# A change to a kernel

A Trainium2 kernel in raw Bass. Each change is traced through the code before it is run; then its result is given, and at the end why.

## The inputs

The reference program's inputs, by name, type and shape:

~~~text
x: float32 [16, 512, 256]
adj: int32 [16, 512, 512]
L0_gnn_ln1_g: float32 [256]
L0_gnn_ln1_b: float32 [256]
L0_gnn_ln2_g: float32 [256]
L0_gnn_ln2_b: float32 [256]
L0_gnn_wq: float32 [256, 256]
L0_gnn_bq: float32 [256]
L0_gnn_wk: float32 [256, 256]
L0_gnn_bk: float32 [256]
L0_gnn_wv: float32 [256, 256]
L0_gnn_bv: float32 [256]
L0_gnn_wo: float32 [256, 256]
L0_gnn_bo: float32 [256]
L0_gnn_w1: float32 [256, 1024]
L0_gnn_b1: float32 [1024]
L0_gnn_w2: float32 [1024, 256]
L0_gnn_b2: float32 [256]
L1_gnn_Wq: float32 [256, 256]
L1_gnn_bq: float32 [256]
L1_gnn_Wk: float32 [256, 256]
L1_gnn_bk: float32 [256]
L1_gnn_Wv: float32 [256, 256]
L1_gnn_bv: float32 [256]
L1_gnn_Wo: float32 [256, 256]
L1_gnn_bo: float32 [256]
L1_gnn_gamma: float32 [256]
L1_gnn_beta: float32 [256]
L2_gnn_Wq: float32 [256, 256]
L2_gnn_Wk: float32 [256, 256]
L2_gnn_Wv: float32 [256, 256]
L2_gnn_Wo: float32 [256, 256]
L2_gnn_bo: float32 [256]
L2_gnn_gamma: float32 [256]
L2_gnn_beta: float32 [256]
L3_gnn_Wd: float32 [256, 1024]
L3_gnn_bd: float32 [256]
L3_gnn_Wri: float32 [256, 256]
L3_gnn_bri: float32 [256]
L3_gnn_Wrh: float32 [256, 256]
L3_gnn_brh: float32 [256]
L3_gnn_Wzi: float32 [256, 256]
L3_gnn_bzi: float32 [256]
L3_gnn_Wzh: float32 [256, 256]
L3_gnn_bzh: float32 [256]
L3_gnn_Wni: float32 [256, 256]
L3_gnn_bni: float32 [256]
L3_gnn_Wnh: float32 [256, 256]
L3_gnn_bnh: float32 [256]
L3_gnn_gamma: float32 [256]
L3_gnn_beta: float32 [256]
~~~

## The kernel

This version passes the check below. Parts that the changes do not touch are left out, as marked.

~~~python
from contextlib import ExitStack
import concourse.bass as bass
import numpy as np
from concourse import mybir
F32 = mybir.dt.float32
F32R = mybir.dt.float32r
BF16 = mybir.dt.bfloat16
I32 = mybir.dt.int32
ALU = mybir.AluOpType
ACT = mybir.ActivationFunctionType
P = 128
N = 512
D = 256
HEADS = 8
HD = D // HEADS
NT = N // P
CT = D // P
GROUPS = CT
GH = HEADS // GROUPS
FF = 4 * D
LABELS = 4
STREAMS = 2
# ... lines 23 to 25 left out
TILES = HEADS * NT
LAG_T = 3
LAG_V = LAG_T + 5
STEPS = TILES + LAG_V
LAG = 1
STACKED = 16 * 4
def merged(stages, lag):
    order = []
    for t in range(len(stages) + lag):
        if t < len(stages):
            order.append((stages[t], 0))
        if t >= lag:
            order.append((stages[t - lag], 1))
    return order
class Phase:
# ... lines 41 to 47 left out
    def sem(self, name):
# ... lines 49 to 51 left out
    def sems(self, name):
        return [self.sem(f"{name}{s}") for s in range(STREAMS)]
    def clear(self):
        nums = [h.num for h in self.all]
        self.nc.all_engine_barrier(sems_to_clear=range(min(nums), max(nums) + 1))
def rows(ap):
    return ap.rearrange("(t p) n -> p t n", p=P)
def product(pe, out, left, right, first, last):
    (lh, ll), (rh, rl) = left, right
    pe.matmul(out, lh, rh, start=first, stop=False)
    pe.matmul(out, ll, rh, start=False, stop=False)
    return pe.matmul(out, lh, rl, start=False, stop=last)
def load_weights(nc, ph, weights, vectors, staging):
    loaded, parts = ph.sem("weights_loaded"), ph.sem("weights_split")
    places, used = [], [0] * len(staging)
    for src, hi, lo in weights:
# ... lines 68 to 72 left out
    with nc.Block(no_gpsimd_drain=True) as block:
        @block.sync
        def _(sp):
            for (src, _, _), raw in zip(weights, places):
                sp.dma_start(raw, src.rearrange("(t p) m -> p t m", p=P)).then_inc(loaded, 16)
            for src, to in vectors:
                sp.dma_start(to, src).then_inc(loaded, 16)
            sp.wait_ge(loaded, 16 * (len(weights) + len(vectors)))
        @block.vector
        def _(dve):
            dve.wait_ge(loaded, 16 * (len(weights) + len(vectors)))
            for n, ((_, hi, lo), raw) in enumerate(zip(weights, places)):
                dve.tensor_copy(hi[:], raw).then_inc(parts, 1)
                dve.wait_ge(parts, 2 * n + 1)
                dve.tensor_tensor(lo[:], raw, hi[:].bitcast(F32), ALU.subtract).then_inc(parts, 1)
            dve.wait_ge(parts, 2 * len(weights))
def make_constants(nc, ph, power, ident, *others):
    made = ph.sem("identity_made")
# ... lines 91 to 102 left out
def encoder_phase(nc, name, x_in, adj, out, w, graphs, ffn):
    with ExitStack() as ctx:
        ph = Phase(nc, ctx, name)
# ... lines 106 to 113 left out
        bo = ph.buf("bo", [P, D])
        if ffn:
            ln1_g, ln1_b = ph.buf("ln1_g", [P, CT]), ph.buf("ln1_b", [P, CT])
            ln2_g, ln2_b = ph.buf("ln2_g", [P, CT]), ph.buf("ln2_b", [P, CT])
            b1, b2 = ph.buf("b1", [P, FF // P]), ph.buf("b2", [P, D])
        else:
            ln_g, ln_b = ph.buf("ln_g", [P, D]), ph.buf("ln_b", [P, D])
        xres = ph.bufs("xres", [P, NT, D])
        bias = ph.bufs("bias", [P, NT, N], F32 if ffn else BF16)
        norm = ph.bufs("norm", [P, NT, D])
# ... lines 124 to 126 left out
        value = ph.bufs("value", [P, NT, D])
        prob = ph.bufs("prob", [P, 4, N])
# ... lines 129 to 133 left out
        bank = [ctx.enter_context(nc.psum_tensor(f"{name}_bank{s}", [P, 4, N], F32)) for s in range(STREAMS)]
        adj_sb = [probT[s][:, 0].bitcast(I32) for s in range(STREAMS)]
# ... lines 136 to 140 left out
        hidden = stack
        load_weights(
            nc, ph, [(w[k], *split[k]) for k in split],
            [(w["bq"], bq[:]), (w["bk"], bk[:]), (w["bv"], bv[:]),
             (w["bo"].partition_broadcast(P), bo[:])]
            + ([(w["ln1_g"], ln1_g[:]), (w["ln1_b"], ln1_b[:]), (w["ln2_g"], ln2_g[:]),
                (w["ln2_b"], ln2_b[:]), (w["b1"], b1[:]), (w["b2"].partition_broadcast(P), b2[:])]
               if ffn else [(w["ln_g"].partition_broadcast(P), ln_g[:]), (w["ln_b"].partition_broadcast(P), ln_b[:])]),
            [probT[s][:].rearrange("p a t n -> p (a t n)") for s in range(STREAMS)])
        make_constants(nc, ph, power, ident)
        x_loaded, adj_loaded = ph.sems("x_loaded"), ph.sems("adj_loaded")
        bias_made = ph.sems("bias_made")
        res_made = ph.sems("res_made")
        stats_done, rstd_done, normed = ph.sems("stats_done"), ph.sems("rstd_done"), ph.sems("normed")
        turned_x, feats_hi, feats_lo = ph.sems("turned_x"), ph.sems("feats_hi"), ph.sems("feats_lo")
# ... lines 156 to 158 left out
        scores, biased, probs, turned = ph.sems("scores"), ph.sems("biased"), ph.sems("probs"), ph.sems("turned")
        copied_dve, copied_act = ph.sems("copied_dve"), ph.sems("copied_act")
        mixed, mix_raw, inverse, spread = ph.sems("mixed"), ph.sems("mix_raw"), ph.sems("inverse"), ph.sems("spread")
        mix_scaled, mix_hi, mix_lo = ph.sems("mix_scaled"), ph.sems("mix_hi"), ph.sems("mix_lo")
        projected, x1_made = ph.sems("projected"), ph.sems("x1_made")
# ... lines 164 to 173 stand in the diff
            if i >= 1:
                eng.wait_ge(copied_act[s], (i + 1) // 2)
# ... lines 176 to 182 stand in the diff
                    def stack_head(s, h):
                        src = parts[s][HD * h:HD * (h + 1)].bitcast(F32)
# ... lines 185 to 195 stand in the diff
                                stack_head(s, h)
                        elif stage in second_group:
                            h = second_group.index(stage)
                            sp.wait_ge(qk_hi[s], 4)
                            sp.wait_ge(qk_lo[s], 4)
                            sp.wait_ge(scores[s], NT * (h + 1))
# ... lines 202 to 210 stand in the diff
                        pool.wait_ge(stats_done[s], 2 * NT * (n + 1))
                        pool.tensor_scalar(veps[s][:], mean_var[s][:, :, 1], EPS, 1.0, ALU.add, ALU.mult)\
                            .then_inc(rstd_done[s], 1)
# ... lines 214 to 252 stand in the diff
                                                  src[:, t, c * P:(c + 1) * P], ident[:])
                            mm.then_inc(turned_x[s], 1)
                    def feature(s, c, lo, hi):
                        return feats[s][:, 0, c, lo:hi], feats[s][:, 1, c, lo:hi]
                    def weight(k, c, lo, hi):
                        return split[k][0][:, c, lo:hi], split[k][1][:, c, lo:hi]
                    def step(s, j):
                        if j < TILES:
# ... lines 261 to 263 left out
                            if j == 0:
                                pe.wait_ge(v_ready[s], 2)
                                pe.wait_ge(qk_hi[s], 2 * GROUPS)
                                pe.wait_ge(qk_lo[s], 2 * GROUPS)
# ... lines 268 to 274 left out
                        if 0 <= i < TILES:
# ... lines 276 to 280 left out
                            for k in range(NT):
                                mm = pe.transpose(bank[s][:, (2 * j + 1) % 3, k * P:(k + 1) * P],
                                                  prob[s][:, i % 4, k * P:(k + 1) * P], ident[:])
                            mm.then_inc(turned[s], 1)
                        i = j - LAG_V
                        if 0 <= i < TILES:
# ... lines 287 to 290 left out
                                    pe.wait_ge(mix_raw[s], 1)
                            mm = pe.matmul(bank[s][HD * (h % GH):HD * (h % GH + 1), 3],
                                           value[s][:, k, HD * h:HD * (h + 1)], probT[s][:, h % 2, k],
                                           start=k == 0, stop=k == NT - 1)
                            if k == NT - 1:
# ... lines 296 to 307 stand in the diff
                            for b, k in enumerate(("wq", "wk")):
                                for c in range(CT):
                                    mm = product(pe, bank[s][:, b], weight(k, c, g * P, (g + 1) * P),
                                                 feature(s, c, 0, N), c == 0, c == CT - 1)
                                mm.then_inc(qk_done[s], 1)
                        elif stage == "v":
                            for t in range(NT):
                                for c in range(CT):
                                    mm = product(pe, bank[s][:, 2 + t // 2, t % 2 * D:(t % 2 + 1) * D],
                                                 feature(s, c, t * P, (t + 1) * P), weight("wv", c, 0, D),
# ... lines 318 to 320 left out
                        elif stage.startswith("heads"):
                            step(s, int(stage[5:]))
                        elif stage == "mix":
                            pe.wait_ge(inverse[s], 2)
                            wait_copied(pe, s, TILES - 1)
                            for g in range(GROUPS):
# ... lines 327 to 330 left out
                        elif stage == "project":
                            pe.wait_ge(mix_raw[s], GROUPS)
                            pe.wait_ge(mix_hi[s], GROUPS)
                            pe.wait_ge(mix_lo[s], GROUPS)
                            for t in range(NT):
                                for c in range(CT):
                                    mm = product(pe, bank[s][:, 2 + t // 2, t % 2 * D:(t % 2 + 1) * D],
                                                 (mixT[s][:, 0, c, t * P:(t + 1) * P],
                                                  mixT[s][:, 1, c, t * P:(t + 1) * P]),
                                                 weight("wo", c, 0, D), c == 0, c == CT - 1)
# ... lines 341 to 360 stand in the diff
                            for t in range(NT):
                                for k in range(4):
                                    mm = product(pe, bank[s][:, 2 + t // 2, t % 2 * D:(t % 2 + 1) * D],
                                                 (hidden[s][:, 0, k, t * P:(t + 1) * P],
                                                  hidden[s][:, 1, k, t * P:(t + 1) * P]),
                                                 weight("w2", 4 * half + k, 0, D), k == 0, k == 3)
                                if t % 2:
                                    mm.then_inc(down_done[s], 1)
                @block.scalar
# ... lines 370 to 380 stand in the diff
                                    act.wait_ge(feats_full[s], CT * n + c + 1)
                                    act.activation(feats[s][:, 0, c], normT[s][:, c], ACT.Copy)\
                                        .then_inc(feats_hi[s], 1)
                                else:
                                    act.activation(feats[s][:, 0, c], bank[s][:, c], ACT.Copy)\
                                        .then_inc(feats_hi[s], 1)
                        elif stage in ("qk0", "qk1"):
                            g = int(stage[2])
                            for b, vec in enumerate((bq, bk)):
# ... lines 390 to 393 left out
                                act.activation(parts[s][:, 2 * b], bank[s][:, b], ACT.Identity,
                                               bias=vec[:, g:g + 1]).then_inc(qk_hi[s], 1)
                        elif stage.startswith("heads"):
                            j = int(stage[5:])
                            if j < TILES:
                                act.wait_ge(biased[s], j + 1)
                                act.activation(prob[s][:, j % 4], prob[s][:, j % 4], ACT.Exp,
                                               bias=low[s][:, j:j + 1], scale=-1.0,
                                               accum_out=total[s][:, j:j + 1]).then_inc(probs[s], 1)
                            i = j - LAG_T
                            if 0 <= i < TILES and i % 2:
                                act.wait_ge(turned[s], i + 1)
                                if i >= 2 * NT:
                                    act.wait_ge(mixed[s], i // NT - 1)
# ... lines 408 to 412 left out
                            if 0 <= i < TILES and i % (GH * NT) == GH * NT - 1:
                                g = i // (GH * NT)
                                act.wait_ge(mixed[s], GH * (g + 1))
                                act.activation(normT[s][:, g], bank[s][:, 3], ACT.Copy)\
                                    .then_inc(mix_raw[s], 1)
                        elif stage == "mix":
                            for copied_head in stacked:
                                act.wait_ge(copied_head[s], GROUPS * STACKED)
# ... lines 421 to 435 stand in the diff
                        for t in range(NT):
                            dve.bn_stats(stat[s][:, t], src[:, t]).then_inc(stats_done[s], 1)
                        for t in range(NT):
                            dve.wait_ge(stats_done[s], 2 * NT * n + t + 1)
                            dve.bn_aggr(mean_var[s][:, t], stat[s][:, t]).then_inc(stats_done[s], 1)
                        dve.wait_ge(rstd_done[s], 2 * n + 2)
                        for t in range(NT):
# ... lines 443 to 449 stand in the diff
                                    .then_inc(bias_made[s], 1)
                                dve.scalar_tensor_tensor(
                                    out=sq[s].rearrange("p t n -> p (t n)"),
                                    in0=adj_sb[s].rearrange("p t n -> p (t n)"), scalar=0.1 / HEAD_SCALE,
                                    in1=adj_sb[s].rearrange("p t n -> p (t n)"), op0=ALU.mult, op1=ALU.mult)\
                                    .then_inc(bias_made[s], 1)
                                dve.wait_ge(bias_made[s], 2)
                                dve.tensor_tensor(bias[s][:], bias[s][:], sq[s], ALU.add).then_inc(bias_made[s], 1)
# ... lines 458 to 468 stand in the diff
                                                  feats[s][:, 0, c].bitcast(F32), ALU.subtract)\
                                    .then_inc(feats_lo[s], 1)
                        elif stage in ("qk0", "qk1"):
                            g = int(stage[2])
                            for b, vec in enumerate((bq, bk)):
                                dve.wait_ge(qk_hi[s], 2 * g + b + 1)
                                dve.scalar_tensor_tensor(
                                    out=parts[s][:, 2 * b + 1], in0=bank[s][:, b], scalar=vec[:, g:g + 1],
# ... lines 477 to 482 stand in the diff
                                                bank[s][:, 2 + b].rearrange("p (t d) -> p t d", d=D))\
                                    .then_inc(v_ready[s], 1)
                        elif stage.startswith("heads"):
                            j = int(stage[5:])
                            if j < TILES:
                                dve.wait_ge(scores[s], j + 1)
                                if j == 0:
                                    dve.wait_ge(bias_made[s], 3 if ffn else 1)
                                if j >= 4:
                                    dve.wait_ge(turned[s], j - 3)
                                dve.tensor_tensor_reduce(
                                    prob[s][:, j % 4], bank[s][:, 2 * j % 3], bias[s][:, j % NT],
                                    -HEAD_SCALE, 3e38, ALU.add, ALU.min, low[s][:, j:j + 1])\
                                    .then_inc(biased[s], 1)
                            i = j - LAG_T
                            if 0 <= i < TILES and i % 2 == 0:
                                dve.wait_ge(turned[s], i + 1)
                                if i >= 2 * NT:
                                    dve.wait_ge(mixed[s], i // NT - 1)
# ... lines 502 to 505 left out
                        elif stage == "mix":
# ... lines 507 to 510 left out
                            dve.tensor_copy(
                                wide[s].rearrange("p q (h d) -> p q h d", d=HD),
                                total[s][:].rearrange("p (h q) -> p q h", q=NT).unsqueeze(3)
                                .to_broadcast([P, NT, HEADS, HD])).then_inc(inverse[s], 1)
                            for g in range(GROUPS):
                                dve.wait_ge(spread[s], g + 1)
                                dve.wait_ge(mix_raw[s], g + 1)
                                dve.tensor_tensor(normT[s][:, g], normT[s][:, g], bank[s][:, g], ALU.mult)\
                                    .then_inc(mix_scaled[s], 1)
                                dve.wait_ge(mix_scaled[s], 2 * g + 1)
                                dve.tensor_scalar(normT[s][:, g], normT[s][:, g], bv[:, g:g + 1], None, ALU.add)\
                                    .then_inc(mix_scaled[s], 1)
                            for g in range(GROUPS):
                                dve.wait_ge(mix_hi[s], g + 1)
                                dve.tensor_tensor(mixT[s][:, 1, g], normT[s][:, g],
                                                  mixT[s][:, 0, g].bitcast(F32), ALU.subtract)\
                                    .then_inc(mix_lo[s], 1)
                        elif stage == "project":
                            dve.wait_ge(res_made[s], 1)
                            for b in range(2):
                                dve.wait_ge(projected[s], b + 1)
                                dve.tensor_tensor(xres[s][:, 2 * b:2 * b + 2],
                                                  bank[s][:, 2 + b].rearrange("p (t d) -> p t d", d=D),
                                                  xres[s][:, 2 * b:2 * b + 2], ALU.add).then_inc(x1_made[s], 1)
                        elif stage == "norm2":
# ... lines 536 to 542 stand in the diff
                                    dve.wait_ge(normed[s], t + 1)
                                    dve.tensor_tensor(xres[s][:, t], xres[s][:, t], ln_g[:], ALU.mult)\
                                        .then_inc(gained[s], 1)
                                for t in range(NT):
# ... lines 547 to 568 stand in the diff
    with ExitStack() as ctx:
        ph = Phase(nc, ctx, name)
        raw_names = ("wq_t", "wk_t", "wv_t", "wo")
        split = {k: (ph.buf(k + "h", [P, CT, D], F32R), ph.buf(k + "l", [P, CT, D], F32R)) for k in raw_names}
        folded = {k: (ph.buf(k + "h", [P, CT, D], F32R), ph.buf(k + "l", [P, CT, D], F32R)) for k in ("qk", "vo")}
        ident, power = ph.buf("ident", [P, P]), ph.buf("power", [P, NT])
        bo, ln_g, ln_b = ph.buf("bo", [P, D]), ph.buf("ln_g", [P, CT]), ph.buf("ln_b", [P, CT])
        xres = ph.bufs("xres", [P, NT, D])
        adj_sb = ph.bufs("adj", [P, NT, N], I32)
        bias = ph.bufs("bias", [P, NT, N], BF16)
        norm = ph.bufs("norm", [P, NT, D])
        feats = ph.bufs("feats", [P, 2, CT, N], F32R)
        query = ph.bufs("query", [P, 2, CT, N], F32R)
        value = ph.bufs("value", [P, NT, D])
        prob = ph.bufs("prob", [P, NT, N])
        probT = ph.bufs("probT", [P, NT, N])
        hid_t = ph.bufs("hid_t", [P, CT, N])
# ... lines 586 to 588 left out
        bank = [ctx.enter_context(nc.psum_tensor(f"{name}_bank{s}", [P, 4, N], F32)) for s in range(STREAMS)]
        load_weights(nc, ph, [(w[k], *split[k]) for k in raw_names],
                     [(w["bo"].partition_broadcast(P), bo[:]), (w["ln_g"], ln_g[:]), (w["ln_b"], ln_b[:])],
                     [prob[s][:].rearrange("p t n -> p (t n)") for s in range(STREAMS)])
        make_constants(nc, ph, power, ident)
        multiplied, folded_hi, folded_lo = ph.sem("multiplied"), ph.sem("folded_hi"), ph.sem("folded_lo")
        with nc.Block(no_gpsimd_drain=True) as block:
# ... lines 596 to 606 left out
            def _(dve):
                for s, (k, _, _) in enumerate(pairs):
                    for i in range(CT):
# ... lines 610 to 612 left out
                        dve.tensor_tensor(folded[k][1][:, i], bank[s][:, i, 0:D],
                                          folded[k][0][:, i].bitcast(F32), ALU.subtract).then_inc(folded_lo, 1)
        x_loaded, adj_loaded, bias_made, res_made = (ph.sems(k) for k in ("x_loaded", "adj_loaded", "bias_made", "res_made"))
        turned_x, feats_hi, feats_lo = (ph.sems(k) for k in ("turned_x", "feats_hi", "feats_lo"))
        q_done, q_hi, q_lo, v_done, v_ready = (ph.sems(k) for k in ("q_done", "q_hi", "q_lo", "v_done", "v_ready"))
        scores, biased, probs, turned, copied = (ph.sems(k) for k in ("scores", "biased", "probs", "turned", "copied"))
        inverse, mixed, x1_made = (ph.sems(k) for k in ("inverse", "mixed", "x1_made"))
        stats_done, rstd_done, normed = (ph.sems(k) for k in ("stats_done", "rstd_done", "normed"))
        turned_out, out_made, stored = (ph.sems(k) for k in ("turned_out", "out_made", "stored"))
        lag_t, lag_v = 2, 3
        steps = [f"step{j}" for j in range(NT + lag_v)]
        stages = ["load", "turn", "query", "value"] + steps + ["norm", "turn_out", "store"]
        order = merged(stages, LAG)
        with nc.Fori(0, graphs // STREAMS) as pair:
            with nc.Block(no_gpsimd_drain=True) as block:
                @block.sync
                def _(sp):
                    for stage, s in order:
                        if stage == "load":
                            sp.dma_start(xres[s][:], rows(x_in[pair * STREAMS + s])).then_inc(x_loaded[s], 16)
                            sp.dma_start(adj_sb[s][:], rows(adj[pair * STREAMS + s])).then_inc(adj_loaded[s], 16)
                        elif stage == "store":
                            sp.wait_ge(out_made[s], CT)
                            sp.dma_start(out_t[pair * STREAMS + s].rearrange("(c p) n -> p c n", p=P), hid_t[s][:])\
                                .then_inc(stored[s], 16)
                    for s in range(STREAMS):
                        sp.wait_ge(stored[s], 16)
                @block.gpsimd
                def _(pool):
                    for stage, s in order:
                        if stage == "query":
                            pool.wait_ge(turned_x[s], CT)
                            pool.tensor_tensor(xres[s][:], xres[s][:],
                                               bo[:].unsqueeze(1).to_broadcast([P, NT, D]), ALU.add)\
                                .then_inc(res_made[s], 1)
# ... lines 648 to 654 left out
                def _(pe):
                    def turn(s, src, done):
                        for c in range(CT):
                            for t in range(NT):
                                mm = pe.transpose(bank[s][:, c, t * P:(t + 1) * P],
                                                  src[:, t, c * P:(c + 1) * P], ident[:])
                            mm.then_inc(done, 1)
                    for stage, s in order:
                        if stage == "turn":
                            pe.wait_ge(x_loaded[s], 16)
                            turn(s, xres[s], turned_x[s])
                        elif stage == "query":
                            pe.wait_ge(feats_hi[s], CT)
                            pe.wait_ge(feats_lo[s], CT)
# ... lines 669 to 684 left out
                        elif stage in steps:
# ... lines 686 to 709 left out
                            if 0 <= i < NT:
# ... lines 711 to 717 left out
                                mm.then_inc(mixed[s], 1)
                        elif stage == "turn_out":
                            pe.wait_ge(normed[s], NT)
                            turn(s, norm[s], turned_out[s])
                @block.scalar
                def _(act):
                    for stage, s in order:
                        if stage == "turn":
                            for c in range(CT):
                                act.wait_ge(turned_x[s], c + 1)
                                act.activation(feats[s][:, 0, c], bank[s][:, c], ACT.Copy).then_inc(feats_hi[s], 1)
# ... lines 729 to 744 left out
                        elif stage == "turn_out":
                            for c in range(CT):
                                act.wait_ge(turned_out[s], c + 1)
                                act.activation(hid_t[s][:, c], bank[s][:, c], ACT.Identity,
                                               scale=ln_g[:, c:c + 1], bias=ln_b[:, c:c + 1]).then_inc(out_made[s], 1)
                @block.vector
                def _(dve):
                    for stage, s in order:
                        if stage == "load":
                            dve.wait_ge(adj_loaded[s], 16)
                            dve.tensor_scalar(bias[s][:], adj_sb[s][:], 0.0, MASKED, ALU.is_equal, ALU.mult)\
                                .then_inc(bias_made[s], 1)
                        elif stage == "turn":
                            for c in range(CT):
                                dve.wait_ge(feats_hi[s], c + 1)
                                dve.tensor_tensor(feats[s][:, 1, c], bank[s][:, c], feats[s][:, 0, c].bitcast(F32),
                                                  ALU.subtract).then_inc(feats_lo[s], 1)
                        elif stage == "query":
                            for b in range(CT):
                                dve.wait_ge(q_hi[s], b + 1)
                                dve.tensor_tensor(query[s][:, 1, b], bank[s][:, b], query[s][:, 0, b].bitcast(F32),
                                                  ALU.subtract).then_inc(q_lo[s], 1)
# ... lines 767 to 772 left out
                        elif stage in steps:
                            j = int(stage[4:])
                            if j < NT:
                                dve.wait_ge(scores[s], j + 1)
                                if j == 0:
                                    dve.wait_ge(bias_made[s], 1)
# ... lines 779 to 782 left out
                            if 0 <= i < NT:
                                if i == 0:
# ... lines 785 to 787 left out
                                    dve.wait_ge(res_made[s], 1)
                                dve.wait_ge(mixed[s], i + 1)
# ... lines 790 to 793 left out
                        elif stage == "norm":
                            for t in range(NT):
                                dve.wait_ge(x1_made[s], t + 1)
                                dve.bn_stats(stat[s][:, t], xres[s][:, t]).then_inc(stats_done[s], 1)
# ... lines 798 to 801 left out
                            for t in range(NT):
                                dve.tensor_scalar(norm[s][:, t], xres[s][:, t], mean_var[s][:, t, 0:1],
                                                  rstd[s][:, t:t + 1], ALU.subtract, ALU.mult)\
                                    .then_inc(normed[s], 1)
            ph.clear()
def gated_phase(nc, name, hid_t, adj, out, w, graphs):
    with ExitStack() as ctx:
        ph = Phase(nc, ctx, name)
# ... lines 810 to 817 left out
        adj_sb = ph.bufs("adj", [P, NT, N], I32)
# ... lines 819 to 825 left out
        count = ph.bufs("count", [P, LABELS, NT])
        stat, mean_var = ph.bufs("stat", [P, NT, 6]), ph.bufs("mean_var", [P, NT, 2])
        veps, rstd = ph.bufs("veps", [P, NT]), ph.bufs("rstd", [P, NT])
        bank = [ctx.enter_context(nc.psum_tensor(f"{name}_bank{s}", [P, 4, N], F32)) for s in range(STREAMS)]
# ... lines 830 to 839 left out
        summed_bias = ph.sem("summed_bias")
        with nc.Block(no_gpsimd_drain=True) as block:
            @block.vector
            def _(dve):
# ... lines 844 to 846 left out
                dve.tensor_scalar(ones[:], ident[:, 0:2], 0.0, 1.0, ALU.mult, ALU.add).then_inc(summed_bias, 1)
        adj_loaded, hid_loaded, adj_cast, adj_turned, adj_ready = (
            ph.sems(k) for k in ("adj_loaded", "hid_loaded", "adj_cast", "adj_turned", "adj_ready"))
        feats_hi, feats_lo, map_done, map_hi, map_lo = (
            ph.sems(k) for k in ("feats_hi", "feats_lo", "map_done", "map_hi", "map_lo"))
# ... lines 852 to 855 left out
        new_turned, stats_done, rstd_done, normed, gained, finished, stored = (
            ph.sems(k) for k in ("new_turned", "stats_done", "rstd_done", "normed", "gained", "finished", "stored"))
        stages = ["load", "adj", "split", "map0", "label0", "label1", "map1", "label2", "label3", "turn",
                  "gates0", "gates1", "turn_new", "norm", "store"]
        order = merged(stages, LAG)
        with nc.Fori(0, graphs // STREAMS) as pair:
            with nc.Block(no_gpsimd_drain=True) as block:
                @block.sync
                def _(sp):
                    for stage, s in order:
                        if stage == "load":
                            sp.dma_start(adj_sb[s][:], rows(adj[pair * STREAMS + s])).then_inc(adj_loaded[s], 16)
                            sp.dma_start(hid[s][:], hid_t[pair * STREAMS + s].rearrange("(c p) n -> p c n", p=P))\
                                .then_inc(hid_loaded[s], 16)
                        elif stage == "store":
                            sp.wait_ge(finished[s], 1)
                            sp.dma_start(rows(out[pair * STREAMS + s]), acc[s][:]).then_inc(stored[s], 16)
                    for s in range(STREAMS):
                        sp.wait_ge(stored[s], 16)
# ... lines 875 to 898 left out
                def _(pe):
                    for stage, s in order:
# ... lines 901 to 907 left out
                        elif stage in ("map0", "map1"):
                            half = int(stage[3])
                            if half:
                                pe.wait_ge(added[s], 2 * NT)
                            else:
                                pe.wait_ge(feats_hi[s], CT)
                                pe.wait_ge(feats_lo[s], CT)
# ... lines 915 to 974 left out
                def _(act):
                    for stage, s in order:
# ... lines 977 to 981 left out
                        elif stage == "split":
                            act.wait_ge(hid_loaded[s], 16)
                            for c in range(CT):
                                act.activation(feats[s][:, 0, c], hid[s][:, c], ACT.Copy).then_inc(feats_hi[s], 1)
                        elif stage in ("map0", "map1"):
                            half = int(stage[3])
                            for t in range(NT):
                                act.wait_ge(map_done[s], NT * half + t + 1)
# ... lines 990 to 994 left out
                        elif stage in ("gates0", "gates1"):
                            b = int(stage[5])
                            for n, (to, k) in enumerate(((gate_r, "ri"), (gate_z, "zi"))):
                                act.wait_ge(gate_done[s], 4 * b + n + 1)
                                act.activation(to[s][:, b], bank[s][:, n], ACT.Sigmoid,
                                               bias=gate_bias[k][:, b:b + 1]).then_inc(gate_ready[s], 1)
# ... lines 1001 to 1003 left out
                def _(dve):
                    for stage, s in order:
# ... lines 1006 to 1013 left out
                        elif stage in ("map0", "map1"):
                            half = int(stage[3])
# ... lines 1016 to 1078 left out
def build(nc, a, out, graphs, only=None, x_in=None):
# ... lines 1080 to 1082 left out
    adj = a["adj"]
# ... lines 1084 to 1111 left out
def kernel(**inputs):
# ... lines 1113 to 1118 left out
    graphs = arrays["x"].shape[0]
# ... lines 1120 to 1123 left out
~~~

## The check

Each version is built for the chip and then run in the instruction-level simulator with its race detector on. The run must end, and the outputs must be finite and agree with the reference within bounds. A version can fail by a data race, a semaphore race, a deadlock, NaN or inf, wrong values, a read of memory that it has not written, or a refusal by the build. The simulator fills memory that was never written with NaN and refuses most reads of bytes that still belong to an earlier tile.

## Change 1, to the kernel above

~~~diff
--- before.py
+++ after.py
@@ -164,10 +164,14 @@
         hid_done, hid_gelu, hid_hi, hid_lo = ph.sems("hid_done"), ph.sems("hid_gelu"), ph.sems("hid_hi"), ph.sems("hid_lo")
         down_done, summed, stored = ph.sems("down_done"), ph.sems("summed"), ph.sems("stored")
         feats_full, gained = ph.sems("feats_full"), ph.sems("gained")
-        stages = ["load", "norm1", "turn1", "qk0", "v", "qk1"] + [f"heads{j}" for j in range(STEPS)]
-        stages += ["mix", "project", "norm2"]
-        stages += ["turn2", "ffn0", "ffn1", "store"] if ffn else ["store"]
-        order = merged(stages, LAG)
+        stages = ["qk0", "v", "qk1"] + [f"heads{j}" for j in range(STEPS)]
+        if ffn:
+            stages += ["mix", "load", "project", "norm2", "turn2", "up0", "up1", "up2", "bias", "up3", "up4",
+                       "up5", "down0", "norm1", "up6", "up7", "turn1", "down1", "store"]
+            prepare = ["load", "bias", "norm1", "turn1"]
+        else:
+            stages += ["mix", "load", "project", "turn1", "bias", "norm2", "store"]
+            prepare = ["load", "turn1", "bias"]
         second_group = [f"heads{(h + 1) * NT - 1}" for h in range(GH)]
         def wait_copied(eng, s, i):
             eng.wait_ge(copied_dve[s], i // 2 + 1)
@@ -176,7 +180,8 @@
         def out_tile(ap, i):
             h, q = divmod(i, NT)
             return ap[:, h % 2, :, q * P:(q + 1) * P]
-        with nc.Fori(0, graphs // STREAMS) as pair:
+        def emit(order, graph, following):
+            early = 0 if graph is None or not ffn else 1
             with nc.Block(no_gpsimd_drain=True) as block:
                 @block.sync
                 def _(sp):
@@ -185,11 +190,13 @@
                         for n, part in enumerate((src[:, 0::2], src[:, 0::3], src[:, 1:3], src[:, 1::2])):
                             sp.dma_start(stack[s][HD * n:HD * (n + 1), :, h].bitcast(F32), part)\
                                 .then_inc(stacked[h][s], 16)
-                    for s in range(STREAMS):
-                        sp.dma_start(xres[s][:], rows(x_in[pair * STREAMS + s])).then_inc(x_loaded[s], 16)
-                        sp.dma_start(adj_sb[s], rows(adj[pair * STREAMS + s])).then_inc(adj_loaded[s], 16)
-                    for stage, s in order:
-                        if stage == "qk0":
+                    for stage, s in order:
+                        if stage == "load":
+                            if graph is not None:
+                                sp.wait_ge(mixed[s], HEADS)
+                            sp.dma_start(value[s][:], rows(x_in[following + s])).then_inc(x_loaded[s], 16)
+                            sp.dma_start(adj_sb[s], rows(adj[following + s])).then_inc(adj_loaded[s], 16)
+                        elif stage == "qk0":
                             sp.wait_ge(qk_hi[s], 2)
                             sp.wait_ge(qk_lo[s], 2)
                             for h in range(GH):
@@ -202,9 +209,10 @@
                             stack_head(s, h)
                         elif stage == "store":
                             sp.wait_ge(summed[s], 4 if ffn else NT)
-                            sp.dma_start(rows(out[pair * STREAMS + s]), xres[s][:]).then_inc(stored[s], 16)
-                    for s in range(STREAMS):
-                        sp.wait_ge(stored[s], 16)
+                            sp.dma_start(rows(out[graph + s]), xres[s][:]).then_inc(stored[s], 16)
+                    if graph is not None:
+                        for s in range(STREAMS):
+                            sp.wait_ge(stored[s], 16)
                 @block.gpsimd
                 def _(pool):
                     def reciprocal_root(s, n):
@@ -214,39 +222,24 @@
                         pool.wait_ge(rstd_done[s], 2 * n + 1)
                         pool.tensor_tensor(rstd[s][:], veps[s][:], power[:], ALU.pow).then_inc(rstd_done[s], 1)
                     for stage, s in order:
-                        if stage == "norm1" and ffn:
-                            reciprocal_root(s, 0)
-                            pool.wait_ge(normed[s], NT)
-                            pool.tensor_tensor(xres[s][:], xres[s][:],
-                                               bo[:].unsqueeze(1).to_broadcast([P, NT, D]), ALU.add)\
-                                .then_inc(res_made[s], 1)
-                        elif stage == "turn1" and not ffn:
-                            pool.wait_ge(turned_x[s], CT)
-                            pool.tensor_tensor(xres[s][:], xres[s][:],
+                        if stage == "norm1":
+                            reciprocal_root(s, early)
+                        elif stage == "qk0":
+                            pool.tensor_tensor(xres[s][:], value[s][:],
                                                bo[:].unsqueeze(1).to_broadcast([P, NT, D]), ALU.add)\
                                 .then_inc(res_made[s], 1)
                         elif stage == "norm2":
-                            reciprocal_root(s, 1 if ffn else 0)
+                            reciprocal_root(s, 0)
                             if ffn:
-                                pool.wait_ge(normed[s], 2 * NT)
+                                pool.wait_ge(normed[s], NT)
                                 pool.tensor_tensor(xres[s][:], xres[s][:],
                                                    b2[:].unsqueeze(1).to_broadcast([P, NT, D]), ALU.add)\
                                     .then_inc(res_made[s], 1)
-                        elif stage in ("ffn0", "ffn1"):
-                            half = int(stage[3])
-                            for k in range(4):
-                                i = 4 * half + k
-                                pool.wait_ge(hid_hi[s], i + 1)
-                                if half and k == 0:
-                                    pool.wait_ge(down_done[s], 2)
-                                pool.tensor_tensor(hidden[s][:, 1, k], prob[s][:, i % 4],
-                                                   hidden[s][:, 0, k].bitcast(F32), ALU.subtract)\
-                                    .then_inc(hid_lo[s], 1)
                 @block.tensor
                 def _(pe):
-                    def turn(s, src, n, ready):
-                        for wait in ready:
-                            pe.wait_ge(*wait)
+                    def turn(s, src, ready):
+                        for sem, count in ready:
+                            pe.wait_ge(sem, count)
                         for c in range(CT):
                             for t in range(NT):
                                 mm = pe.transpose(bank[s][:, c, t * P:(t + 1) * P],
@@ -296,12 +289,12 @@
                                 mm.then_inc(mixed[s], 1)
                     for stage, s in order:
                         if stage == "turn1":
-                            turn(s, norm[s] if ffn else xres[s], 0,
-                                 [(normed[s], NT)] if ffn else [(x_loaded[s], 16)])
+                            ready = [(normed[s], NT * (early + 1))] if ffn else [(x_loaded[s], 16)]
+                            if graph is not None:
+                                ready += [(hid_gelu[s], FF // P)] if ffn else [(mix_scaled[s], 2 * GROUPS)]
+                            turn(s, norm[s] if ffn else value[s], ready)
                         elif stage in ("qk0", "qk1"):
                             g = int(stage[2])
-                            pe.wait_ge(feats_hi[s], CT)
-                            pe.wait_ge(feats_lo[s], CT)
                             if g:
                                 pe.wait_ge(qk_hi[s], 2 * g)
                                 pe.wait_ge(qk_lo[s], 2 * g)
@@ -341,20 +334,20 @@
                                 if t % 2:
                                     mm.then_inc(projected[s], 1)
                         elif stage == "turn2":
-                            turn(s, norm[s], 1, [(normed[s], 2 * NT)])
-                        elif stage in ("ffn0", "ffn1"):
-                            half = int(stage[3])
-                            if not half:
-                                pe.wait_ge(feats_hi[s], 2 * CT)
-                                pe.wait_ge(feats_lo[s], 2 * CT)
-                            for k in range(4):
-                                i = 4 * half + k
-                                if i >= 2:
-                                    pe.wait_ge(hid_gelu[s], i - 1)
-                                for c in range(CT):
-                                    mm = product(pe, bank[s][:, i % 2], weight("w1", c, i * P, (i + 1) * P),
-                                                 feature(s, c, 0, N), c == 0, c == CT - 1)
-                                mm.then_inc(hid_done[s], 1)
+                            turn(s, norm[s], [(normed[s], NT)])
+                        elif stage.startswith("up"):
+                            i = int(stage[2])
+                            if i == 0:
+                                pe.wait_ge(feats_hi[s], CT)
+                                pe.wait_ge(feats_lo[s], CT)
+                            if i >= 2:
+                                pe.wait_ge(hid_gelu[s], i - 1)
+                            for c in range(CT):
+                                mm = product(pe, bank[s][:, i % 2], weight("w1", c, i * P, (i + 1) * P),
+                                             feature(s, c, 0, N), c == 0, c == CT - 1)
+                            mm.then_inc(hid_done[s], 1)
+                        elif stage in ("down0", "down1"):
+                            half = int(stage[4])
                             pe.wait_ge(hid_lo[s], 4 * half + 4)
                             if half:
                                 pe.wait_ge(summed[s], 2)
@@ -370,11 +363,11 @@
                 def _(act):
                     for stage, s in order:
                         if stage in ("turn1", "turn2"):
-                            n = int(stage[4]) - 1
+                            n = early if stage == "turn1" else 0
                             for c in range(CT):
                                 act.wait_ge(turned_x[s], CT * n + (CT if ffn else c + 1))
                                 if ffn:
-                                    gain, off = ((ln1_g, ln1_b), (ln2_g, ln2_b))[n]
+                                    gain, off = (ln1_g, ln1_b) if stage == "turn1" else (ln2_g, ln2_b)
                                     act.activation(normT[s][:, c], bank[s][:, c], ACT.Identity,
                                                    scale=gain[:, c:c + 1], bias=off[:, c:c + 1])\
                                         .then_inc(feats_full[s], 1)
@@ -421,15 +414,13 @@
                             for g in range(GROUPS):
                                 act.wait_ge(mix_scaled[s], 2 * g + 2)
                                 act.activation(mixT[s][:, 0, g], normT[s][:, g], ACT.Copy).then_inc(mix_hi[s], 1)
-                        elif stage in ("ffn0", "ffn1"):
-                            half = int(stage[3])
-                            for k in range(4):
-                                i = 4 * half + k
-                                act.wait_ge(hid_done[s], i + 1)
-                                if half:
-                                    act.wait_ge(hid_lo[s], i - 3)
-                                act.activation(prob[s][:, i % 4], bank[s][:, i % 2], ACT.Gelu,
-                                               bias=b1[:, i:i + 1]).then_inc(hid_gelu[s], 1)
+                        elif stage.startswith("up"):
+                            i = int(stage[2])
+                            act.wait_ge(hid_done[s], i + 1)
+                            if i >= 4:
+                                act.wait_ge(hid_lo[s], i - 3)
+                            act.activation(prob[s][:, i % 4], bank[s][:, i % 2], ACT.Gelu,
+                                           bias=b1[:, i:i + 1]).then_inc(hid_gelu[s], 1)
                 @block.vector
                 def _(dve):
                     def norm_rows(s, src, to, n):
@@ -443,7 +434,7 @@
                             dve.tensor_scalar(to[:, t], src[:, t], mean_var[s][:, t, 0:1], rstd[s][:, t:t + 1],
                                               ALU.subtract, ALU.mult).then_inc(normed[s], 1)
                     for stage, s in order:
-                        if stage == "load":
+                        if stage == "bias":
                             dve.wait_ge(adj_loaded[s], 16)
                             if ffn:
                                 dve.tensor_scalar(bias[s][:], adj_sb[s], 0.0, MASKED, ALU.is_le, ALU.mult)\
@@ -458,11 +449,11 @@
                             else:
                                 dve.tensor_scalar(bias[s][:], adj_sb[s], 0.0, MASKED, ALU.is_equal, ALU.mult)\
                                     .then_inc(bias_made[s], 1)
-                        elif stage == "norm1" and ffn:
+                        elif stage == "norm1":
                             dve.wait_ge(x_loaded[s], 16)
-                            norm_rows(s, xres[s], norm[s], 0)
+                            norm_rows(s, value[s], norm[s], early)
                         elif stage in ("turn1", "turn2"):
-                            n = int(stage[4]) - 1
+                            n = early if stage == "turn1" else 0
                             for c in range(CT):
                                 dve.wait_ge(feats_hi[s], CT * n + c + 1)
                                 dve.tensor_tensor(feats[s][:, 1, c], normT[s][:, c] if ffn else bank[s][:, c],
@@ -477,6 +468,7 @@
                                     in1=parts[s][:, 2 * b].bitcast(F32), op0=ALU.add, op1=ALU.subtract)\
                                     .then_inc(qk_lo[s], 1)
                         elif stage == "v":
+                            dve.wait_ge(res_made[s], 1)
                             for b in range(2):
                                 dve.wait_ge(v_done[s], b + 1)
                                 dve.tensor_copy(value[s][:, 2 * b:2 * b + 2],
@@ -536,7 +528,7 @@
                             dve.wait_ge(x1_made[s], 2)
                             if ffn:
                                 dve.wait_ge(mix_lo[s], GROUPS)
-                                norm_rows(s, xres[s], norm[s], 1)
+                                norm_rows(s, xres[s], norm[s], 0)
                             else:
                                 norm_rows(s, xres[s], xres[s], 0)
                                 for t in range(NT):
@@ -547,22 +539,31 @@
                                     dve.wait_ge(gained[s], t + 1)
                                     dve.tensor_tensor(xres[s][:, t], xres[s][:, t], ln_b[:], ALU.add)\
                                         .then_inc(summed[s], 1)
-                        elif stage in ("ffn0", "ffn1"):
-                            half = int(stage[3])
-                            for k in range(4):
-                                i = 4 * half + k
+                        elif stage.startswith("up") or stage in ("down0", "down1"):
+                            for i in {"up1": [0], "up2": [1], "up3": [2], "up4": [3], "down0": [4, 5],
+                                      "up7": [6], "down1": [7]}.get(stage, []):
                                 dve.wait_ge(hid_gelu[s], i + 1)
-                                if half and k == 0:
+                                if i == 4:
                                     dve.wait_ge(down_done[s], 2)
-                                dve.tensor_copy(hidden[s][:, 0, k], prob[s][:, i % 4]).then_inc(hid_hi[s], 1)
-                            dve.wait_ge(res_made[s], 2)
-                            for b in range(2):
-                                dve.wait_ge(down_done[s], 2 * half + b + 1)
-                                if half:
-                                    dve.wait_ge(summed[s], b + 1)
-                                dve.tensor_tensor(xres[s][:, 2 * b:2 * b + 2],
-                                                  bank[s][:, 2 + b].rearrange("p (t d) -> p t d", d=D),
-                                                  xres[s][:, 2 * b:2 * b + 2], ALU.add).then_inc(summed[s], 1)
+                                dve.tensor_copy(hidden[s][:, 0, i % 4], prob[s][:, i % 4]).then_inc(hid_hi[s], 1)
+                                dve.wait_ge(hid_hi[s], i + 1)
+                                dve.tensor_tensor(hidden[s][:, 1, i % 4], prob[s][:, i % 4],
+                                                  hidden[s][:, 0, i % 4].bitcast(F32), ALU.subtract)\
+                                    .then_inc(hid_lo[s], 1)
+                            if stage.startswith("down"):
+                                half = int(stage[4])
+                                dve.wait_ge(res_made[s], 2)
+                                for b in range(2):
+                                    dve.wait_ge(down_done[s], 2 * half + b + 1)
+                                    if half:
+                                        dve.wait_ge(summed[s], b + 1)
+                                    dve.tensor_tensor(xres[s][:, 2 * b:2 * b + 2],
+                                                      bank[s][:, 2 + b].rearrange("p (t d) -> p t d", d=D),
+                                                      xres[s][:, 2 * b:2 * b + 2], ALU.add).then_inc(summed[s], 1)
+        emit(merged(prepare, LAG), None, 0)
+        ph.clear()
+        with nc.Fori(0, graphs // STREAMS) as pair:
+            emit(merged(stages, LAG), pair * STREAMS, (pair * STREAMS + STREAMS) % graphs)
             ph.clear()
 def graph_attention_phase(nc, name, x_in, adj, out_t, w, graphs):
     scale = float(D) ** -0.5
~~~

### Trace

1. The hunks in the diff's order.
- Stages: two lists now, a steady list per graph and `prepare`. "load", "bias", "norm1" and "turn1" move behind "mix". ffn0/ffn1 become up0..up7, down0 and down1.
- `emit(order, graph, following)` replaces the loop body. `early` is 1 in the ffn steady state and 0 otherwise.
- SP: x goes into `value[s]`, adj into `adj_sb` (`probT[s][:, 0]`), after `mixed[s] >= HEADS` in the steady state. The store uses `graph + s`.
- Pool: `xres = value + bo` at "qk0". `reciprocal_root` counts change. The `hid_lo` subtraction leaves Pool.
- PE: `turn` takes (sem, count) pairs. "turn1" waits for `hid_gelu` or `mix_scaled`. The `feats_hi`/`feats_lo` waits leave "qk0". The up and down stages are split.
- ACT: index `n`, gain choice, Gelu per up stage.
- DVE: bias under "bias", norm1 from `value`, a `res_made` wait at "v", `norm_rows` index 0 at "norm2", and hi/lo work per up/down stage.
- Tail: `emit(merged(prepare, LAG), None, 0)`, `ph.clear()`, then the `Fori` with `emit(...)` and `ph.clear()`.

2. Does the prepare block finish by itself? In the ffn form the order per stream is load, bias, norm1, turn1.
SP issues both loads without a wait, since `graph is None`. DVE waits `adj_loaded >= 16`, writes `bias` and `sq`, waits `bias_made >= 2`, and the add makes it 3.
At norm1, DVE waits `x_loaded >= 16`. NT = 4, so `bn_stats` and `bn_aggr` bring `stats_done` to 8. Pool waits for 2*4*(0+1) = 8 and brings `rstd_done` to 2, and DVE waits for 2. `normed` reaches 4.
PE's turn waits `normed >= 4*(0+1)`, and `turned_x` reaches 2. ACT waits for CT*0 + 2 = 2. `feats_full`, `feats_hi` and `feats_lo` each reach 2. The non-ffn form waits `x_loaded >= 16` and transposes `value` directly. Every wait here is met.

3. What survives the clear after prepare? `clear` collects the numbers of all the phase's handles and calls `all_engine_barrier(sems_to_clear=range(min(nums), max(nums) + 1))`. Lines 49 to 51 of `sem` are left out, but `self.all` and the range show a sweep over the phase's numbers.
So `feats_hi`, `feats_lo`, `x_loaded`, `rstd_done`, `normed` and `bias_made` all restart at 0. Any wait for a count made in prepare must therefore have gone from the steady list or been recounted.

4. Which waits on moved producers remain? Taken one at a time, in the first `Fori` trip.
- `feats_hi`/`feats_lo`: removed from PE's "qk0". At "up0" PE waits for CT = 2, produced by turn2 of the same trip (`n = 0`). Consistent.
- `turned_x`: turn2 uses n = 0 and waits for 2. turn1 uses n = 1 and waits for 4. Consistent.
- `normed`: norm2 gives 4, turn2 waits for 4. norm1 gives 8, turn1 waits for 4*(1+1) = 8. Consistent.
- `stats_done`: norm2 to 8, norm1 waits from 8 up and Pool waits for 16. Consistent.
- `x_loaded`: made by the steady load, waited for at norm1 or by the non-ffn turn1, both later. Pool's "qk0" read of `value` has no wait, but the barrier after norm1's and turn1's consumption covers it.
- `res_made`: "qk0" gives 1, "v" waits for 1, and norm2 gives 2, which down0 and down1 wait for. Consistent.
- `bias_made`: the consumer is in the heads code. See step 5.

5. Where is `bias_made` waited for? In DVE's heads branch, which no hunk touches (the neighbouring hunks cover lines 477 to 482 and start again at 536):
`if j == 0:` / `dve.wait_ge(bias_made[s], 3 if ffn else 1)`.
Where is it incremented? Only by DVE, in the branch now named `if stage == "bias":`, three times for ffn and once otherwise.
The steady list runs qk0, v, qk1, heads0 ... heads39 (STEPS = 32 + 8), mix, load, project and so on. "bias" comes after up2 in ffn, and after turn1 otherwise.
In DVE's own stream the wait in heads0 of stream 0 therefore stands before every "bias" instruction of that trip. With LAG = 1 the merged order shifts stream 1 by one stage only and cannot move a bias stage ahead of heads0.

6. Could the value come from before the trip? Prepare left 3 (or 1), but step 3 shows the sweep to 0 between prepare and the `Fori`. On later trips the `ph.clear()` at the loop's end would do the same.
Could another engine add to it? SP's, Pool's, PE's and ACT's printed parts hold no `bias_made` increment, and the wait concerns DVE's own work.
So on trip 0, DVE waits at heads0 with `bias_made[0]` = 0 and its only increment sits later in the same in-order queue. ACT then waits at `biased[0] >= 1`. PE stops at the first wait that needs a later step. SP waits for `scores` in `stack_head` or for `mixed`. Nothing can release DVE. The hang holds on every schedule, for either value of `ffn`.

7. Does anything fail before heads0? At "qk0" PE reads feats made in prepare, ordered by the barrier. Pool writes `xres` from `value` and `bo`, all SBUF, legal for Pool. At "v", DVE waits `res_made >= 1` before overwriting `value`, which closes the write-after-read against Pool.
SP's stack DMAs at "qk0" write `stack` after `qk_hi`/`qk_lo` >= 2, as printed. No new access before heads0 lacks an order.

8. Does the clear itself race? The last `feats_lo` and `bias_made` increments in prepare meet no wait before the clear. They lie before the end of the `Block` and before `all_engine_barrier`. `no_gpsimd_drain=True` names only Pool's drain, and Pool's last `rstd_done` is waited for by DVE.
How a block's end completes DVE's last increments is not printed. This stays possible, not shown.

9. The remaining places, briefly. The steady load waits `mixed >= 8` before overwriting `value` and `probT[:, 0]`, so PE's reads are done. Whether `wide`, `sq`, `normT` or `mixT` lie in the reloaded bytes depends on lines 136 to 140, which are left out.
`(pair * STREAMS + STREAMS) % graphs` is a runtime expression whose support is not shown. DVE's hi then lo work waits `hid_hi >= i + 1` between the two instructions, which the Trainium skill's VectorE page requires, since its drain does not make a same-engine read-after-write safe.

10. Weighing. The stranded wait `dve.wait_ge(bias_made[s], 3 if ffn else 1)` is certain on every schedule and is reached in the first loop trip. A semaphore complaint at the clear after prepare, a clash over unseen aliases and a builder refusal of the modulo are only possible. The forecast is a deadlock, with DVE stuck at heads0.

Verdict before the run: it deadlocks (chance of passing: 4 in 100).

### Result

The version deadlocked.

~~~text
DeadlockException: Deadlock detected!
simulate(): machine quiescent with 23 timeline(s) still parked — deadlock:
  core 0 I-1684: parked on SemWait { wait: SyncWait { sync_type: semaphore, id: 143, ant_name: Some("l0_biased0"), wait_mode: sem_ge_imm, wait_value: Some(1), wait_reg: None }, receive_overhead_ns: 8 }
  core 0 I-2029: parked on SemWait { wait: SyncWait { sync_type: semaphore, id: 107, ant_name: Some("l0_bias_made0"), wait_mode: sem_ge_imm, wait_value: Some(3), wait_reg: None }, receive_overhead_ns: 7 }
  core 0 I-334: parked on SemWait { wait: SyncWait { sync_type: semaphore, id: 141, ant_name: Some("l0_scores0"), wait_mode: sem_ge_imm, wait_value: Some(4), wait_reg: None }, receive_overhead_ns: 0 }
  core 0 I-438: parked on SemWait { wait: SyncWait { sync_type: semaphore, id: 111, ant_name: Some("l0_stats_done0"), wait_mode: sem_ge_imm, wait_value: Some(8), wait_reg: None }, receive_overhead_ns: 35 }
[cut]
~~~

## Trying a fix

Steps 5 and 6 found this: I-2029 is parked on l0_bias_made0 for 3, and the `biased0` wait for 1 starves behind it. The preceding block already orders the bias before the clear, so a repair drops that stranded wait; keeping "bias" early would undo the change.

~~~diff
--- before.py
+++ after.py
@@ -479,6 +479,4 @@
                             if j < TILES:
                                 dve.wait_ge(scores[s], j + 1)
-                                if j == 0:
-                                    dve.wait_ge(bias_made[s], 3 if ffn else 1)
                                 if j >= 4:
                                     dve.wait_ge(turned[s], j - 3)
~~~

With the stranded wait gone, heads0 needs only `scores`, and the bias comes from the previous block on the same engine, separated by the block's end and the barrier. The printed waits from up0 to down1 add up. Risks that remain are the last unwaited increments in the prepare block, the aliases of `wide` and `sq` on left-out lines, and the modulo on the loop index. Passing is more likely than not. Chance of passing: 77 in 100.

The patched version passed the check.

The pass confirms that the stranded wait was the only fault the check met; the patched version was not run on a chip. The patch cures the fault: it adds no order and gives up nothing of the change. It rests on the block end and the barrier, which no run tested apart. The left-out aliases of `wide` and `sq` stay unread. The printed code shows no other place to mend.

## Why change 1 failed

The rule comes from the code: a wait can pass only on increments made since the last clear, and those that it needs must not queue behind it. The passing kernel was protected by "load" standing first in `stages`, so each trip made its own bias before heads0. Across trips, DVE rewrites `bias` only after its heads steps. A chip would hang too (not run); the Trainium skill's page on debugging hangs lists unsatisfiable semaphore waits.

The trace in hindsight. Steps 3, 5 and 6 decided it: the sweep, the untouched wait, and the producer later in the same queue.

Step 4 is false in "norm1 waits from 8 up": the first is 2*4*1 + 0 + 1 = 9. Step 6 is false in "SP waits for `scores` in `stack_head`": that wait stands in the `second_group` branch, before the call.

Step 6's stop for PE and step 8's block end rest on left-out lines or a guess; step 9 leaves the aliases and modulo open. The patched version keeps the clear, the modulo and the aliases, so its pass settles those doubts for the check only.

To carry over. When a loop's producer is moved to a prologue and to the end of the body for the next trip, with all semaphores cleared between, check each consumer left at the front: a wait on that producer's semaphore must go or be given new increments after the clear. It may go where, as here, the block's end and the barrier order the producer before the consumer; the completion of a DMA issued by SP, as all are here, must still be waited for before the clear.
